# A change to a kernel

A Trainium2 kernel in raw Bass. Each change is traced through the code before it is run; then its result is given, and at the end why.

## The inputs

From the reference program:

~~~python
kernel_name = 'mk_adaln_d2_jaxref_r8_e8c1d2'
~~~

The reference program's inputs, by name, type and shape:

~~~text
L0_attn_x: float32 [8, 1024, 128]
L0_attn_W_in: float32 [128, 512]
L0_attn_conv_w: float32 [256, 1, 4]
L0_attn_conv_b: float32 [256]
L0_attn_W_x: float32 [256, 33]
L0_attn_W_dt: float32 [1, 256]
L0_attn_b_dt: float32 [256]
L0_attn_A_log: float32 [256, 16]
L0_attn_D_param: float32 [256]
L0_attn_W_out: float32 [256, 128]
L0_ffn_router_w: float32 [128, 8]
L0_ffn_w1: float32 [8, 128, 128]
L0_ffn_w2: float32 [8, 128, 128]
L0_ffn_shared_gate_up: float32 [128, 256]
L0_ffn_shared_down: float32 [128, 128]
L0_ffn_shared_gate_w: float32 [128, 1]
L0_c: float32 [8, 128]
L0_wmod: float32 [128, 768]
L1_attn_W_in: float32 [256, 128]
L1_attn_conv_w: float32 [128, 3]
L1_attn_W_x: float32 [96, 128]
L1_attn_W_dt: float32 [128, 64]
L1_attn_b_dt: float32 [128]
L1_attn_A_log: float32 [128, 16]
L1_attn_D_param: float32 [128]
L1_attn_W_C: float32 [128, 16]
L1_attn_W_out: float32 [128, 128]
L1_ffn_gate_w: float32 [8, 128]
L1_ffn_gate_b: float32 [8]
L1_ffn_expert_w: float32 [8, 128, 128]
L1_ffn_expert_b: float32 [8, 128]
L1_c: float32 [8, 128]
L1_wmod: float32 [128, 768]
~~~

## The kernel

This version passes the check below. Parts that the changes do not touch are left out, as marked.

~~~python
from contextlib import ExitStack
import concourse.bass as bass
from concourse import mybir
F32 = mybir.dt.float32
ALU = mybir.AluOpType
ACT = mybir.ActivationFunctionType
AX = mybir.AxisListType
P = 128
NB = 8
T = 1024
D = 128
DI = 256
NS = 16
NE = 8
R1 = 64
TILES = T // P
CH = 512
NC = T // CH
TPC = CH // P
H0 = DI // P
SHI = 4
SLO = NS // SHI
R = P // SLO
KPH = P // R
TAPS0 = 4
TAPS1 = 3
GATE_MIN = 0.25
EPS = 1e-5
MB = 3
HALF = KPH * SHI
S0 = KPH * H0 * NC * SHI
S1 = KPH * NC * SHI
KS0 = S0 // SHI
KS1 = S1 // SHI
# ... lines 35 to 37 left out
def adaln_blocks(nc, x_in, w, rows0_dram, rows1_dram, comb0_dram, comb1_dram, gates_dram, out):
    with ExitStack() as ctx:
        def sb(name, shape):
            return ctx.enter_context(nc.sbuf_tensor(name, shape, F32))
# ... lines 42 to 51 left out
        def at(s, t, n):
            return t * per[s.name] + n + 1
# ... lines 54 to 61 left out
        router = sb("router", [P, NE + 1])
# ... lines 63 to 73 stand in the diff
        w_out1 = sb("w_out1", [P, D])
        gate_w1 = sb("gate_w1", [P, NE])
# ... lines 76 to 90 left out
        mods = sb("mods", [P, 2, 6, NB])
# ... lines 92 to 100 left out
        stats = sb("stats", [P, TILES, 6])
        mean_var = sb("mean_var", [P, TILES, 2])
        var_eps = sb("var_eps", [P, TILES])
        rstd = sb("rstd", [P, TILES])
        shift = sb("shift", [P, TILES])
# ... lines 106 to 111 stand in the diff
        zs1 = sb("zs1", [P, T])
        conv0_bc = zs[:, 0, :].rearrange("p (k d) -> p k d", k=TAPS0)
        conv1_bc = zs[:, 1, 0:TAPS1 * D].rearrange("p (k d) -> p k d", k=TAPS1)
# ... lines 115 to 117 left out
        dt1 = sb("dt1", [P, T])
        dtx1 = sb("dtx1", [P, T])
        gate_tmp = dtx[:, 0, :]
# ... lines 121 to 126 stand in the diff
        da = sb("da", [P, DR, CH])
# ... lines 128 to 134 left out
        lg = sb("lg", [P, TILES, NE])
        ex = sb("ex", [P, TILES, NE])
# ... lines 137 to 143 left out
        combT = sb("combT", [NE + 1, T])
# ... lines 145 to 147 left out
        shared = sb("shared", [P, CH])
# ... lines 149 to 152 left out
        mm = ps("mm", [P, MB, CH])
        s_load = sem("s_load", False)
        s_const = sem("s_const", False)
        s_setup_pe = sem("s_setup_pe", False)
# ... lines 157 to 159 left out
        s_x = sem("s_x")
# ... lines 161 to 166 left out
        s_in = sem("s_in")
# ... lines 168 to 171 left out
        s_cmat = sem("s_cmat")
# ... lines 173 to 180 left out
        s_comb_row = [[sem(f"s_comb_row{f}{c}") for c in range(NC)] for f in range(2)]
# ... lines 182 to 189 left out
        s_hsum = sem("s_hsum")
        s_y1 = sem("s_y1")
        s_y2 = sem("s_y2")
        s_wg = sem("s_wg")
        s_out0 = sem("s_out0")
        s_xr0 = sem("s_xr0")
        s_cy = sem("s_cy")
        s_out1 = sem("s_out1")
        s_o1 = sem("s_o1")
        s_o1T = sem("s_o1T")
        s_xr2 = sem("s_xr2")
        s_lg = sem("s_lg")
        s_route = sem("s_route")
        s_ex = sem("s_ex")
        s_sg = sem("s_sg")
        s_combT = sem("s_combT")
        s_combT_act = sem("s_combT_act")
        s_crow = [sem(f"s_crow{i}") for i in range(3)]
        s_h1 = sem("s_h1")
# ... lines 209 to 211 left out
        s_hws = sem("s_hws")
        s_hwu = sem("s_hwu")
        s_hw1 = sem("s_hw1")
        s_ffn = sem("s_ffn")
# ... lines 216 to 336 stand in the diff
        for c in range(NC):
            s = S0 + 12 * c
            plan(MOE1, "pe", s + 1, "bias1", c)
            for e in range(NE):
                r = s + 1 + (5 * e) // 4
                plan(MOE1, "pool", r, "hw1", c, e)
                plan(MOE1, "pe", r + 1, "second1", c, e)
                plan(MOE1, "sp", r - 4 if c or e > 2 else s - 8, "comb_rep", NC * EXP0 + c * NE + e)
# ... lines 345 to 362 stand in the diff
            n = step + AHEAD[engine]
            n = min(max(n, -1), S0 - 1 if stage == IN1 else STEPS - 1)
# ... lines 365 to 451 left out
        def seq_slice(b):
            return slice(b, b + 1) if isinstance(b, int) else bass.ds(b, 1)
# ... lines 454 to 464 left out
        def bank_use(piece, args):
# ... lines 466 to 473 left out
            if piece == "cmat":
                return ("cmat", args[0]), s_cmat, args[0] + 1
            if piece in ("dtpre1", "dtpre0"):
# ... lines 477 to 485 stand in the diff
                return (("h1", c, e),) + freed
            if piece == "second0" and args[1] == 0:
                return ("acc", 0, args[0]), s_ffn, args[0] + 1
            if piece == "bias1":
                return ("acc", 1, args[0]), s_ffn, NC + args[0] + 1
# ... lines 491 to 499 stand in the diff
        for n in range(-1, STEPS):
# ... lines 501 to 510 left out
        before = {}
# ... lines 512 to 528 left out
        loads = [
            (w_in0[:], w["w_in0"]), (conv0_bc, w["conv0"].partition_broadcast(P)), (conv_b0[:], w["conv_b0"]),
# ... lines 531 to 538 stand in the diff
        N_LOAD = 16 * len(loads)
        @block.sync
        def _(sp_):
            for dst, src in loads:
                sp_.dma_start(dst, src).then_inc(s_load, 16)
# ... lines 544 to 549 left out
            def wait_all(*pairs):
                pairs = [(s, value(v)) for s, v in pairs]
                for s, v in pairs:
                    sp_.wait_ge(s, v)
# ... lines 554 to 570 left out
            def gate_load(t, g):
# ... lines 572 to 574 left out
                dst = gate_b[:, g - 1:g, :] if g else gate_a[:]
                sp_.dma_start(dst, gates_dram[g, seq_slice(t - LAG[stage]), :].partition_broadcast(P)
                              ).then_inc(s_gate[g], 16)
            def fill_b(t, lay, c):
# ... lines 579 to 591 left out
            def rows(t, lay):
                if lay:
                    wait_all((s_xdbl_act, at(s_xdbl_act, t, NC)), (s_brep[1][0], at(s_brep[1][0], t, 0)),
                             (s_brep[1][1], at(s_brep[1][1], t, 0)))
                    sp_.dma_start(rows1_dram, xdbl[0:NS, :]).then_inc(s_rows[1], 16)
                else:
                    wait_all((s_xdbl_act, at(s_xdbl_act, t, 2 * NC)), (s_brep[0][0], at(s_brep[0][0], t, 0)),
                             (s_brep[0][1], at(s_brep[0][1], t, 16 * SLO)), (s_crep, at(s_crep, t, 0)))
# ... lines 600 to 607 stand in the diff
                old = n - 3
                if old < 0:
                    used, v = s_hw1, 0
                elif old >= NC * EXP0:
                    used, v = s_hw1, old - NC * EXP0 + 1
                elif old % EXP0 == NE:
                    used, v = s_hws, old // EXP0 + 1
                else:
                    used, v = s_hw, old // EXP0 * NE + old % EXP0 + 1
# ... lines 617 to 623 stand in the diff
                return v if c is None else v[:, TPC * c:TPC * c + TPC, :]
            def keep_x(t, c):
                wait_all((s_xr1, at(s_xr1, t, c + 1)), (s_x, at(s_x, t, 0)))
                v = slice(TPC * c, TPC * c + TPC)
                sp_.dma_start(xr0[:, v, :], xa[:, v, :]).then_inc(s_keep[c], 16)
            def load_x(t):
                wait_all((s_keep[0], at(s_keep[0], t, 16)), (s_keep[1], at(s_keep[1], t, 16)), (s_xn, at(s_xn, t, 0)))
                sp_.dma_start(xa[:], tiles(x_in, t, None)).then_inc(s_x, 16)
# ... lines 632 to 656 left out
        def _(pool):
            for s in counted:
                pool.sem_inc(s, 1)
            pool.memset(ident[:], 0.0).then_inc(s_const, 1)
            pool.memset(rep[:], 0.0).then_inc(s_const, 1)
            pool.memset(state_sum[:], 0.0).then_inc(s_const, 1)
            pool.memset(eps8[:], EPS).then_inc(s_const, 1)
            pool.memset(neg_half[:], -0.5).then_inc(s_const, 1)
# ... lines 665 to 673 stand in the diff
            n += 1
            for k in range(KPH):
                v = rep[:, k, :].rearrange("p (a r) -> p a r", a=SLO)
                pool.affine_select(out=v, in_=v, compare_op=ALU.not_equal, fill=1.0, base=-R * k,
                                   pattern=[[0, SLO], [-1, R]], channel_multiplier=1).then_inc(s_const, 1)
            n += KPH
            for a in range(SLO):
                pool.wait_ge(s_const, n)
# ... lines 682 to 705 left out
            def dtx_0(t, c, m):
# ... lines 707 to 709 left out
                pool.wait_ge(s_in_act, at(s_in_act, t, IN_0["xs", c, m] + 1))
                pool.tensor_tensor(dtx[:, m, v], dt[:, m, v], xs[:, m, v], ALU.mult).then_inc(s_dtx, 1)
            def dtx_1(t, c):
                v = slice(CH * c, CH * c + CH)
                pool.wait_ge(s_dt, at(s_dt, t, c + 1))
                pool.wait_ge(s_in_act, at(s_in_act, t, IN_1["xs", c] + 1))
# ... lines 716 to 724 stand in the diff
                pool.wait_ge(s_crow[n % 3], at(s_crow[n % 3], t, 16 * (n // 3 + 1)))
                pool.wait_ge(s_sh, at(s_sh, t, c + 1))
                pool.wait_ge(s_hwu, at(s_hwu, t, n - 1))
                pool.tensor_tensor(hw[:, NE % 2, :], shared[:], comb_rep[:, n % 3, :], ALU.mult).then_inc(s_hws, 1)
            def hw1(t, c, e):
                n = NC * EXP0 + NE * c + e
                pool.wait_ge(s_crow[n % 3], at(s_crow[n % 3], t, 16 * (n // 3 + 1)))
                pool.wait_ge(s_hwu, at(s_hwu, t, n - (e > 0)))
                pool.tensor_tensor(hw[:, e % 2, :], comb_rep[:, n % 3, :], hTb[:, 3 + CH * c:3 + CH * c + CH],
                                   ALU.mult).then_inc(s_hw1, 1)
            def moe_sum(t, f, c):
# ... lines 736 to 742 stand in the diff
            do = {"w_gate": w_gate, "rstd": rstd_, "dtx0": dtx_0, "dtx1": dtx_1, "y_gated": y_gated, "hws": hws, "hw1": hw1,
                  "moe_sum": moe_sum}
# ... lines 745 to 766 left out
        def _(act):
# ... lines 768 to 773 left out
            def norm(t, pos, c):
                src = {N_MOE0: xr0, N_MOE1: xr2, N_IN1: xr1, N_IN0: xa}[pos]
                act.wait_ge(s_rstd, at(s_rstd, t, 4 * pos + 4))
                act.wait_ge(s_xnT, at(s_xnT, t, NC * pos))
                for i in range(TPC * c, TPC * c + TPC):
                    ins = act.activation(xn[:, i, :], src[:, i, :], ACT.Identity, bias=shift[:, i:i + 1],
                                         scale=rstd[:, i:i + 1])
                ins.then_inc(s_xn, 1)
# ... lines 782 to 795 stand in the diff
                idx = IN_0[what, c, m]
# ... lines 797 to 803 stand in the diff
                act.activation(dst, bank_of(("in", idx)), ACT.Silu, bias=conv_b0[:, m:m + 1] if what == "xs" else 0.0
                               ).then_inc(s_in_act, 1)
            def silu1(t, what, c):
# ... lines 807 to 815 stand in the diff
                act.wait_ge(s_xdbl, at(s_xdbl, t, NC + c + 1))
                act.wait_ge(s_rows[1], at(s_rows[1], t, 16))
                act.copy(xdbl[:, CH * c:CH * c + CH], bank_of(("xdbl", NC + c))[0:1 + 2 * NS, :]).then_inc(s_xdbl_act, 1)
            def xdbl_1(t, c):
# ... lines 820 to 822 left out
# ... lines 823 to 829 stand in the diff
# ... lines 830 to 832 left out
            def relu_abs0(t, c, m):
                act.wait_ge(s_dtxrep, at(s_dtxrep, t, KS0))
                for s in s_dtrep:
                    act.wait_ge(s, at(s, t, KS0 // 2 * SLO * 16))
                v = slice(CH * c, CH * c + CH)
                relu_abs(t, NC + c * H0 + m, dtx[:, m, v], dt[:, m, v], b_dt0[:, m:m + 1])
            def relu_abs1(t, c):
# ... lines 840 to 844 left out
            def soft(t, lay):
# ... lines 846 to 848 left out
                act.activation(v, v, ACT.Exp, scale=-1.0).then_inc(s_soft, 1)
# ... lines 850 to 867 stand in the diff
                act.wait_ge(s_h1, at(s_h1, t, c * (NE + 2) + e + 1))
# ... lines 869 to 900 left out
        def _(dve):
# ... lines 902 to 930 left out
            for g in range(3):
                for q in range(2):
                    dve.wait_ge(s_setup_pe, 4 + 2 * g + q)
                    dve.tensor_copy(gates[:, g, NB // 2 * q:NB // 2 * q + NB // 2, :].rearrange("p b d -> p (b d)"),
                                    mm[:, q, :]).then_inc(s_setup, 1)
# ... lines 936 to 938 left out
# ... lines 939 to 945 stand in the diff
                    ins = dve.bn_stats(stats[:, i, :], src[:, i, :])
# ... lines 947 to 955 left out
            def step0(t, c, m):
# ... lines 957 to 959 left out
            def step1(t, c):
# ... lines 961 to 964 left out
            def hw0(t, c, e):
# ... lines 966 to 976 left out
            def scale(t, f, c):
                dve.wait_ge(s_hwu, at(s_hwu, t, NC * EXP0 + NE * (c + 1) if f else EXP0 * (c + 1)))
                dve.wait_ge(s_gate[1 + f], at(s_gate[1 + f], t, 16))
                dve.wait_ge(s_xr1, at(s_xr1, t, NC if f else c))
# ... lines 981 to 983 left out
            def y_sum0(t, i):
# ... lines 985 to 991 stand in the diff
                dve.wait_ge(s_out0, at(s_out0, t, c + 1))
                dve.wait_ge(s_keep[c], at(s_keep[c], t, 16))
                v = slice(TPC * c, TPC * c + TPC)
                dve.tensor_tensor(xr0[:, v, :], xr0[:, v, :],
# ... lines 996 to 1020 stand in the diff
            route_step = [0]
            def done(ins):
                ins.then_inc(s_route, 1)
                route_step[0] += 1
            def need(t):
                dve.wait_ge(s_route, at(s_route, t, route_step[0]))
# ... lines 1027 to 1036 stand in the diff
                    need(t)
                    done(dve.tensor_tensor(lg[:], v[:, :, 0:NE], bc(mx[:]), ALU.subtract))
# ... lines 1039 to 1045 left out
            def largest(t, dst):
# ... lines 1047 to 1053 left out
                done(dve.tensor_reduce(mx[:], key[:], AX.X, ALU.max))
# ... lines 1055 to 1063 stand in the diff
                need(t)
# ... lines 1065 to 1071 stand in the diff
                largest(t, pick2)
# ... lines 1073 to 1075 left out
                dve.wait_ge(s_combT, at(s_combT, t, 0))
                done(dve.tensor_tensor(comb[:, :, 0:NE], pick1[:], pr[:], ALU.mult))
                if f == 0:
                    dve.wait_ge(s_sg, at(s_sg, t, 1))
# ... lines 1080 to 1086 stand in the diff
                  "route_second": route_second}
# ... lines 1088 to 1141 left out
        def _(pe):
            pe.wait_ge(s_load, N_LOAD)
            pe.wait_ge(s_setup_act, 1)
            for lay in range(2):
                for j in range(6):
# ... lines 1147 to 1154 stand in the diff
                    for i in range(NB // 2):
# ... lines 1156 to 1158 left out
                    ins.then_inc(s_setup_pe, 1)
            pe.wait_ge(s_setup, N_SETUP)
            pe.wait_ge(s_const, N_CONST)
            def xnT(t, pos, c):
# ... lines 1163 to 1200 left out
            def cmat(t, c):
                v = claim(pe, t, ("cmat", c))
                pe.matmul(v, w_cx1[:], xs1[:, CH * c:CH * c + CH], start=True, stop=True).then_inc(s_cpe, 1)
            def dtpre0(t, c, m):
# ... lines 1205 to 1208 left out
            def dtpre1(t, c):
# ... lines 1210 to 1216 stand in the diff
                    ins = pe.matmul(v[:, width * i:width * (i + 1)], hT[:, 3 + P * i:3 + P * i + P], wr[:],
                                    start=True, stop=True)
# ... lines 1219 to 1232 stand in the diff
                    pe.wait_ge(s_hw, at(s_hw, t, NE * c + e + 1))
                else:
                    pe.wait_ge(s_hws, at(s_hws, t, c + 1))
                for i in range(TPC):
                    ins = pe.matmul(acc[:, D * i:D * i + D], hw[:, e % 2, P * i:P * i + P], w2[:, e, :],
                                    start=(e == 0 and i == 0), stop=(e == NE), skip_group_check=True)
# ... lines 1239 to 1245 stand in the diff
            def second1(t, c, e):
                acc = bank_of(("acc", 1, c))
                pe.wait_ge(s_hw1, at(s_hw1, t, NE * c + e + 1))
# ... lines 1249 to 1251 left out
                ins.then_inc(s_hwu, 1)
            def out0(t, c):
                pe.wait_ge(s_wg, at(s_wg, t, 1))
                pe.wait_ge(s_y2, at(s_y2, t, H0 * (c + 1)))
                v = claim(pe, t, ("out0", c))
                for i in range(TPC):
                    for m in range(H0):
                        ins = pe.matmul(v[:, D * i:D * i + D], y2[:, m, P * i:P * i + P], w_out0g[:, m, :],
# ... lines 1260 to 1270 stand in the diff
                ins.then_inc(s_o1T, 1)
            do = {"xnT": xnT, "in0": in0, "in1": in1, "xdbl0": xdbl_0, "xdbl1": xdbl_1, "cmat": cmat, "dtpre0": dtpre0,
                  "dtpre1": dtpre1, "lg": lg_, "combT": combT_, "h1": h1_, "second0": second0, "bias1": bias1,
                  "second1": second1, "out0": out0, "out1": out1, "out1_T": out1_T}
            def replicate(t, j):
                lay1 = j >= KS0
                kn = KPH if lay1 else H0 * KPH
                c, k = (j - (KS0 if lay1 else 0)) // kn, (j - (KS0 if lay1 else 0)) % kn
                m = k // KPH
                pe.wait_ge(s_dtx, at(s_dtx, t, c + 1) if lay1 else at(s_dtx, t - 1, NC + c * H0 + m + 1))
                pe.wait_ge(s_u, at(s_u, t, SHI * max(j - 1, 0)))
                src = dtx1 if lay1 else dtx[:, m, :]
                pe.matmul(dtx_rep[:, j % 2, :], rep[:, k % KPH, :], src[:, CH * c:CH * c + CH],
                          start=True, stop=True).then_inc(s_dtxrep, 1)
            def state_sums(t, n):
                j, i = n // SHI, n % SHI
                kk, half = j % KPH, j // KPH
# ... lines 1288 to 1290 left out
                else:
# ... lines 1292 to 1298 stand in the diff
                so_far = {}
                for n in range(-1, STEPS):
                    stage = SCAN0 if n < S0 else SCAN1
# ... lines 1302 to 1314 stand in the diff
                        else:
# ... lines 1316 to 1383 left out
~~~

## The check

Each version is built for the chip and then run in the instruction-level simulator with its race detector on. The run must end, and the outputs must be finite and agree with the reference within bounds. A version can fail by a data race, a semaphore race, a deadlock, NaN or inf, wrong values, a read of memory that it has not written, or a refusal by the build. The simulator fills memory that was never written with NaN and refuses most reads of bytes that still belong to an earlier tile.

## Change 1, to the kernel above

~~~diff
--- before.py
+++ after.py
@@ -63,11 +63,7 @@
         w1 = sb("w1", [P, NE + 2, P])
         w2 = sb("w2", [P, NE + 1, D])
         w_in1 = sb("w_in1", [P, 2 * D])
-        w_x1dt = sb("w_x1dt", [R1, D])
         w_x1b = sb("w_x1b", [P, NS])
-        w_x1c = sb("w_x1c", [NS, D])
-        w_dt1 = sb("w_dt1", [R1, D])
-        w_c1 = sb("w_c1", [NS, D])
         b_dt1 = sb("b_dt1", [P, 1])
         a_log1 = sb("a_log1", [P, KPH, SHI])
         d1 = sb("d1", [P, 1])
@@ -106,6 +102,7 @@
         xn = sb("xn", [P, TILES, D])
         hTa = sb("hTa", [P, T + 4])
         hTb = sb("hTb", [P, T + 4])
+        hTc = sb("hTc", [P, T + 4])
         xs = sb("xs", [P, H0, T])
         zs = sb("zs", [P, H0, T])
         xs1 = sb("xs1", [P, T])
@@ -121,6 +118,9 @@
         b_rep = sb("b_rep", [P, NC, SHI, CH])
         c_rep = sb("c_rep", [P, SHI, T])
         w_mod = b_rep[:].rearrange("p c s t -> p (c s t)")[:, 0:2 * 6 * D].rearrange("p (l d) -> p l d", l=2)
+        low_rank = b_rep[:].rearrange("p c s t -> p (c s t)")[:, 2 * 6 * D:2 * 6 * D + 4 * D]
+        w_x1dt, w_dt1 = low_rank[0:R1, 0:D], low_rank[0:R1, D:2 * D]
+        w_x1c, w_c1 = low_rank[0:NS, 2 * D:3 * D], low_rank[0:NS, 3 * D:4 * D]
         gates = c_rep[:].rearrange("p s t -> p (s t)")[:, 0:3 * NB * D].rearrange("p (g b d) -> p g b d", g=3, b=NB)
         dt_rep = sb("dt_rep", [P, 2, CH])
         carry = sb("carry", [P, H0 * KPH, SHI])
@@ -216,121 +216,129 @@
         s_xr1 = sem("s_xr1")
         s_xo = sem("s_xo")
         s_store = [sem(f"s_store{c}") for c in range(NC)]
-        N_CONST = 8 + NE + 1 + KPH + SLO + TAPS0 + TAPS1
+        N_CONST = 9 + NE + 1 + KPH + SLO + TAPS0 + TAPS1
         N_COPIED = 6
         N_MODS = N_COPIED + 4 + 4
         N_SETUP = N_MODS + 3 * 2 + 3 * 4
-        IN0, SCAN0, MOE0, IN1, SCAN1, MOE1 = "in0", "scan0", "moe0", "in1", "scan1", "moe1"
-        LAG = {IN0: 0, SCAN0: 1, MOE0: 2, IN1: 2, SCAN1: 2, MOE1: 3}
+        IN0, SCAN0, ROUTE0, MOE0, IN1, SCAN1, TAIL1, MOE1 = \
+            "in0", "scan0", "route0", "moe0", "in1", "scan1", "tail1", "moe1"
+        LAG = {IN0: 0, SCAN0: 1, ROUTE0: 1, MOE0: 2, IN1: 2, SCAN1: 2, TAIL1: 3, MOE1: 3}
         STEPS = S0 + S1
-        N_MOE0, N_MOE1, N_IN1, N_IN0 = range(4)
-        NORM_MODS = {N_MOE0: (0, 3, MOE0), N_MOE1: (1, 3, MOE1), N_IN1: (1, 0, IN1), N_IN0: (0, 0, IN0)}
+        N_MOE1, N_IN1, N_IN0, N_MOE0 = range(4)
+        NORM_MODS = {N_MOE0: (0, 3, ROUTE0), N_MOE1: (1, 3, MOE1), N_IN1: (1, 0, IN1), N_IN0: (0, 0, IN0)}
         IN_1 = {("xs", c): c for c in range(NC)} | {("zs", c): NC + c for c in range(NC)}
         IN_0 = {("xs", c, m): 2 * NC + 2 * H0 * c + m for c in range(NC) for m in range(H0)} | \
                {("zs", c, m): 2 * NC + 2 * H0 * c + H0 + m for c in range(NC) for m in range(H0)}
         N_ROUTE = (21, 19)
+        ROUTE_FIRST = (N_ROUTE[1], 0)
+        ROUTE_ORDER = (1, 0)
         EXP0 = NE + 1
-        def pair_step(k):
-            return 13 + 3 * k + (k >= 1) + 2 * (k >= 8)
+        END1 = {NC - 1: 0} | {c: c + 1 for c in range(NC - 1)}
+        Y0 = 1
         PLAN = []
         def plan(stage, engine, step, piece, *args):
             PLAN.append((step, stage, engine, piece, args))
-        def plan_norm(stage, pos, at_step):
-            plan(stage, "dve", at_step, "stats", pos)
-            plan(stage, "pool", at_step + 1, "rstd", pos)
+        def plan_norm(stage, pos, steps):
+            plan(stage, "dve", steps[0], "stats", pos)
+            plan(stage, "pool", steps[1], "rstd", pos)
             for c in range(NC):
-                plan(stage, "act", at_step + 3, "norm", pos, c)
-                plan(stage, "pe", at_step + 4, "xnT", pos, c)
-                plan(stage, "act", at_step + 5, "hT", pos, c)
-        def plan_router(stage, f, at_step):
-            plan(stage, "pe", at_step, "lg", f)
-            plan(stage, "dve", at_step + 1, "route_max", f)
-            plan(stage, "act", at_step + 2, "ex", f)
-            plan(stage, "dve", at_step + 3, "route_first", f)
-            plan(stage, "dve", at_step + 4, "route_second", f)
+                plan(stage, "act", steps[2], "norm", pos, c)
+                plan(stage, "pe", steps[3], "xnT", pos, c)
+                plan(stage, "act", steps[4], "hT", pos, c)
+        def plan_router(stage, f, steps):
+            plan(stage, "pe", steps[0], "lg", f)
+            plan(stage, "dve", steps[1], "route_max", f)
+            plan(stage, "act", steps[2], "ex", f)
+            plan(stage, "dve", steps[3], "route_first", f)
+            plan(stage, "dve", steps[4], "route_second", f)
             for c in range(NC):
-                plan(stage, "pe", at_step + 5, "combT", f, c)
-                plan(stage, "act", at_step + 5, "combT", f, c)
+                plan(stage, "pe", steps[5], "combT", f, c)
+                plan(stage, "act", steps[6], "combT", f, c)
+                plan(stage, "sp", steps[6], "comb_store", f, c)
+        def plan_end1(stage, c, steps):
+            plan(stage, "dve", steps[0], "y_sum1", c)
+            plan(stage, "pe", steps[1], "out1", c)
+            plan(stage, "dve", steps[2], "gate1", c)
+            plan(stage, "pe", steps[3], "out1_T", c)
+            plan(stage, "dve", steps[4], "residual1", c)
+        plan_end1(TAIL1, NC - 1, (-1, 0, 1, 2, 3))
+        for c in range(NC - 1):
+            o = S0 + HALF * (c + 1)
+            plan_end1(SCAN1, c, (o + 2, o + 6, o + 7, o + 10, o + 11))
         plan(SCAN0, "sp", 0, "gate_load", 0)
         plan(SCAN0, "sp", 0, "fill_b", 0, 1)
         plan(MOE0, "sp", 0, "gate_load", 1)
         plan(MOE1, "sp", 0, "gate_load", 2)
-        plan_norm(MOE0, N_MOE0, 0)
         plan(SCAN0, "pool", 4, "w_gate")
-        plan_norm(MOE1, N_MOE1, 2)
-        plan_router(MOE0, 0, 6)
-        plan_router(MOE1, 1, 11)
-        for c in range(NC):
-            plan(MOE1, "sp", 17, "comb_store", 1, c)
-        for c in range(NC):
-            plan(MOE0, "sp", 11, "comb_store", 0, c)
         for c in range(NC):
             for p in range((NE + 2) // 2):
-                s = pair_step(c * (NE + 2) // 2 + p)
+                s = 4 * (c * (NE + 2) // 2 + p)
                 for e in (2 * p, 2 * p + 1):
                     plan(MOE0, "pe", s, "h1", c, e)
                     if e < EXP0:
                         plan(MOE0, "act", s + 1, "silu_h", c, e)
                     if e < NE:
-                        plan(MOE0, "dve", s + 2, "hw0", c, e)
-                        plan(MOE0, "pe", s + 3, "second0", c, e)
+                        plan(MOE0, "dve", s + 3, "hw0", c, e)
+                        plan(MOE0, "pe", s + 4, "second0", c, e)
                     if e < EXP0:
                         n = c * EXP0 + e - 3
                         cc, ee = n // EXP0, n % EXP0
-                        r = 11 if n < 0 else pair_step(cc * (NE + 2) // 2 + ee // 2) + 2 + (ee == NE)
+                        r = 0 if n < 0 else 4 * (cc * (NE + 2) // 2 + ee // 2) + 3 + (ee == NE)
                         plan(MOE0, "sp", r, "comb_rep", c * EXP0 + e)
-            plan(MOE0, "dve", s + 2, "shared", c)
-            plan(MOE0, "pool", s + 3, "hws", c)
-            plan(MOE0, "pe", s + 4, "second0", c, NE)
-            plan(MOE0, "dve", s + 5, "scale", 0, c)
-            plan(MOE0, "pool", s + 6, "moe_sum", 0, c)
-            plan(SCAN0, "sp", s + 6, "keep_x", c)
-        plan(IN0, "sp", s + 7, "load_x")
-        plan_norm(IN1, N_IN1, s + 7)
-        o = s + 13
+            plan(MOE0, "dve", s + 3, "shared", c)
+            plan(MOE0, "pool", s + 4, "hws", c)
+            plan(MOE0, "pe", s + 5, "second0", c, NE)
+            plan(MOE0, "dve", s + 7, "scale", 0, c)
+            plan(MOE0, "pool", s + 8, "moe_sum", 0, c)
+            plan(SCAN0, "sp", s + 8, "keep_x", c)
+        plan(IN0, "sp", s + 9, "load_x")
+        plan_norm(MOE1, N_MOE1, (35, 37, 39, 42, 43))
+        plan_router(MOE1, 1, (44, 45, 46, 47, 48, 49, 49))
+        plan_norm(IN1, N_IN1, (45, 46, 48, 50, 51))
         for c in range(NC):
-            plan(IN1, "pe", o, "in1", "xs", c)
-            plan(IN1, "act", o + 1, "silu1", "xs", c)
+            plan(IN1, "pe", 52, "in1", "xs", c)
+            plan(IN1, "act", 53, "silu1", "xs", c)
         for c in range(NC):
-            plan(IN1, "pe", o + 2, "in1", "zs", c)
-            plan(IN1, "act", o + 2, "silu1", "zs", c)
+            plan(IN1, "pe", 54, "in1", "zs", c)
+            plan(IN1, "act", 55, "silu1", "zs", c)
         for c in range(NC):
-            plan(IN1, "pe", o + 3, "xdbl1", c)
-            plan(IN1, "act", o + 3, "xdbl1", c)
+            plan(IN1, "pe", 56, "xdbl1", c)
+            plan(IN1, "act", 57, "xdbl1", c)
         for c in range(NC):
-            plan(IN1, "pe", o + 4, "dtpre1", c)
-            plan(IN1, "act", o + 4, "relu_abs1", c)
-        plan(IN1, "act", o + 5, "soft", 1)
+            plan(IN1, "pe", 58, "dtpre1", c)
+            plan(IN1, "act", 58, "relu_abs1", c)
+        plan(IN1, "act", 59, "soft", 1)
         for c in range(NC):
-            plan(IN1, "pe", o + 5, "cmat", c)
-            plan(IN1, "act", o + 5, "cmat", c)
-            plan(IN1, "dve", o + 6, "step1", c)
-            plan(IN1, "pool", o + 7, "dtx1", c)
-        plan(IN1, "sp", o, "rows", 1)
-        plan(IN1, "sp", o, "fill_b", 1, 0)
+            plan(IN1, "pe", 60, "cmat", c)
+            plan(IN1, "act", 60, "cmat", c)
+            plan(IN1, "dve", 61, "step1", c)
+            plan(IN1, "pool", 62, "dtx1", c)
+        plan(IN1, "sp", 55, "rows", 1)
+        plan(IN1, "sp", 55, "fill_b", 1, 0)
         plan(SCAN1, "sp", S0, "fill_b", 1, 1)
-        plan_norm(IN0, N_IN0, S0 - 5)
+        plan_norm(IN0, N_IN0, (54, 56, 58, 62, 63))
         for c in range(NC):
-            o = S0 + 1 + 7 * c
+            o = S0 + 1 + 8 * c
             for m in range(H0):
-                plan(IN0, "pe", o, "in0", "xs", c, m)
-                plan(IN0, "act", o + 2, "silu0", "xs", c, m)
+                plan(IN0, "pe", o + 2 * m, "in0", "xs", c, m)
+                plan(IN0, "act", o + 4, "silu0", "xs", c, m)
             for m in range(H0):
-                plan(IN0, "pe", o + 3, "in0", "zs", c, m)
-                plan(IN0, "act", o + 4, "silu0", "zs", c, m)
-        o = S0 + 13
+                plan(IN0, "pe", o + 5, "in0", "zs", c, m)
+                plan(IN0, "act", o + 6, "silu0", "zs", c, m)
+        o = S0 + 18
         for c in range(NC):
             plan(IN0, "pe", o, "xdbl0", c)
             plan(IN0, "act", o + 1, "xdbl0", c)
         for c in range(NC):
             for m in range(H0):
-                plan(IN0, "pe", o + 2 + 2 * c, "dtpre0", c, m)
-                plan(IN0, "act", o + 3 + 2 * c, "relu_abs0", c, m)
-        plan(IN0, "act", o + 6, "soft", 0)
+                r = S0 + (20, 22, 24, 24)[c * H0 + m]
+                plan(IN0, "pe", r, "dtpre0", c, m)
+                plan(IN0, "act", r + 1, "relu_abs0", c, m)
+        plan(IN0, "act", S0 + 26, "soft", 0)
         for c in range(NC):
             for m in range(H0):
-                plan(IN0, "dve", o + 7 + 2 * c + m, "step0", c, m)
-                plan(IN0, "pool", o + 8 + 2 * c + m, "dtx0", c, m)
+                plan(IN0, "dve", S0 + 27 + c, "step0", c, m)
+                plan(IN0, "pool", S0 + 28 + c, "dtx0", c, m)
         plan(IN0, "sp", o + 2, "rows", 0)
         plan(IN0, "sp", o + 2, "fill_c")
         plan(IN0, "sp", S0 + HALF + 4, "fill_b", 0, 0)
@@ -345,18 +353,14 @@
             plan(MOE1, "dve", s + 12, "scale", 1, c)
             plan(MOE1, "pool", s + 13, "moe_sum", 1, c)
             plan(MOE1, "sp", s + 13, "store", c)
+        plan_norm(ROUTE0, N_MOE0, (74, 75, 77, 80, 81))
+        plan_router(ROUTE0, 0, (84, 85, 86, 87, 89, 92, 93))
         for i in range(NC * H0):
             plan(SCAN0, "dve", HALF * (i + 1) + 3, "y_sum0", i)
             plan(SCAN0, "pool", HALF * (i + 1) + 4, "y_gated", i)
-        for c in range(NC):
-            plan(SCAN0, "pe", H0 * HALF * (c + 1) + 6, "out0", c)
-            plan(SCAN0, "dve", H0 * HALF * (c + 1) + 7, "residual0", c)
-            o = S0 + HALF * (c + 1)
-            plan(SCAN1, "dve", o + 2, "y_sum1", c)
-            plan(SCAN1, "pe", o + 3, "out1", c)
-            plan(SCAN1, "dve", o + 5, "gate1", c)
-            plan(SCAN1, "pe", o + 6, "out1_T", c)
-            plan(SCAN1, "dve", o + 8, "residual1", c)
+        for c, o in enumerate((40, 72)):
+            plan(SCAN0, "pe", o, "out0", c)
+            plan(SCAN0, "dve", o + 1, "residual0", c)
         AHEAD = {"dve": 0, "act": DR - 1, "pool": -1, "pe": -2, "sp": 2 * SHI}
         beside = {}
         for step, stage, engine, piece, args in sorted(PLAN, key=lambda p: p[0]):
@@ -477,9 +481,9 @@
                 idx = args[0] if piece == "dtpre1" else NC + args[0] * H0 + args[1]
                 return ("dtpre", idx), s_pre, 2 * (idx + 1)
             if piece == "lg":
-                return ("lg",) + args, s_route, N_ROUTE[0] + 1 if args[0] else 3
+                return ("lg",) + args, s_route, ROUTE_FIRST[args[0]] + (1 if args[0] else 3)
             if piece == "combT":
-                return ("combT",) + args, s_combT_act, NC * args[0] + args[1] + 1
+                return ("combT",) + args, s_combT_act, NC * ROUTE_ORDER[args[0]] + args[1] + 1
             if piece == "h1":
                 c, e = args
                 freed = (s_hw, NE * c + e + 1) if e < NE else (s_h1a, EXP0 * (c + 1)) if e == NE else (s_sh, c + 1)
@@ -491,9 +495,9 @@
             if piece == "out0":
                 return ("out0", args[0]), s_xr0, args[0] + 1
             if piece == "out1":
-                return ("out1", args[0]), s_o1, args[0] + 1
+                return ("out1", args[0]), s_o1, END1[args[0]] + 1
             if piece == "out1_T":
-                return ("o1T", args[0]), s_xr2, args[0] + 1
+                return ("o1T", args[0]), s_xr2, END1[args[0]] + 1
             return None
         uses = []
         last = {}
@@ -531,8 +535,8 @@
             (w_x0[:], w["w_x0"]), (w_dt0[:], w["w_dt0"]), (b_dt0[:], w["b_dt0"]), (a_log0[:], w["a_log0"]),
             (d0[:], w["d0"]), (w_out0[:], w["w_out0"]), (router[:], w["router"]), (w1[:], w["w1"]),
             (w2[:], w["w2"]), (w_in1[:], w["w_in1"]), (conv1_bc, w["conv1"].partition_broadcast(P)),
-            (w_x1dt[:], w["w_x1dt"]), (w_x1b[:], w["w_x1b"]), (w_x1c[:], w["w_x1c"]), (w_dt1[:], w["w_dt1"]),
-            (w_c1[:], w["w_c1"]), (b_dt1[:], w["b_dt1"]), (a_log1[:], w["a_log1"]), (d1[:], w["d1"]),
+            (w_x1dt, w["w_x1dt"]), (w_x1b[:], w["w_x1b"]), (w_x1c, w["w_x1c"]), (w_dt1, w["w_dt1"]),
+            (w_c1, w["w_c1"]), (b_dt1[:], w["b_dt1"]), (a_log1[:], w["a_log1"]), (d1[:], w["d1"]),
             (w_out1[:], w["w_out1"]), (gate_w1[:], w["gate_w1"]), (gate_b1[:], w["gate_b1"].partition_broadcast(P)),
             (w_e1[:], w["w_e1"]), (b_e1[:], w["b_e1"]), (c_t[:], w["c_t"]), (w_mod, w["w_mod"]),
         ]
@@ -600,8 +604,8 @@
                     sp_.dma_start(rows0_dram, xdbl[:]).then_inc(s_rows[0], 16)
             def comb_store(t, f, c):
                 cols = slice(CH * c, CH * c + CH)
-                k = NC * f + c + 1
-                wait_all((s_combT_act, at(s_combT_act, t, k)), (s_hw1, at(s_hw1, t, 0)))
+                k = NC * ROUTE_ORDER[f] + c + 1
+                wait_all((s_combT_act, at(s_combT_act, t, k)), (s_hw1, at(s_hw1, t, 0)) if f else (s_hws, at(s_hws, t, NC)))
                 dst, src = (comb1_dram, combT[0:NE, cols]) if f else (comb0_dram, combT[:, cols])
                 sp_.dma_start(dst[:, cols], src).then_inc(s_comb_row[f][c], 16)
             def comb_rep_row(t, n):
@@ -617,7 +621,7 @@
                 f = n >= NC * EXP0
                 c, e = divmod(n - NC * EXP0, NE) if f else divmod(n, EXP0)
                 src = (comb1_dram if f else comb0_dram)[e:e + 1, CH * c:CH * c + CH]
-                wait_all((used, at(used, t, v)), (s_comb_row[f][c], at(s_comb_row[f][c], t, 16)))
+                wait_all((used, at(used, t, v)), (s_comb_row[f][c], at(s_comb_row[f][c], t, 16 if f else 0)))
                 sp_.dma_start(comb_rep[:, n % 3:n % 3 + 1, :], src.partition_broadcast(P)).then_inc(s_crow[n % 3], 16)
             def tiles(dram, b, c):
                 v = dram[seq_slice(b), :, :].rearrange("o (i p) d -> (o p) i d", p=P)
@@ -665,9 +669,10 @@
             pool.memset(neg_one[:], -1.0).then_inc(s_const, 1)
             pool.memset(hTa[:], 0.0).then_inc(s_const, 1)
             pool.memset(hTb[:], 0.0).then_inc(s_const, 1)
+            pool.memset(hTc[:], 0.0).then_inc(s_const, 1)
             for e in range(NE):
                 pool.memset(rev[:, e:e + 1], float(NE - e)).then_inc(s_const, 1)
-            n = 8 + NE
+            n = 9 + NE
             pool.wait_ge(s_const, n)
             pool.affine_select(out=ident[:], in_=ident[:], compare_op=ALU.not_equal, fill=1.0, base=0,
                                pattern=[[-1, P]], channel_multiplier=1).then_inc(s_const, 1)
@@ -716,9 +721,9 @@
                 pool.tensor_tensor(dtx1[:, v], dt1[:, v], xs1[:, v], ALU.mult).then_inc(s_dtx, 1)
             def y_gated(t, i):
                 c, m = i // H0, i % H0
-                pool.wait_ge(s_y1, at(s_y1, t, i + 1))
+                pool.wait_ge(s_y1, at(s_y1, t, Y0 + i + 1))
                 pool.wait_ge(s_out0, at(s_out0, t, c))
-                pool.wait_ge(s_o1T, at(s_o1T, t, 0))
+                pool.wait_ge(s_o1T, at(s_o1T, t, 1))
                 pool.tensor_tensor(y2[:, m, :], y1[:], zs[:, m, CH * c:CH * c + CH], ALU.mult).then_inc(s_y2, 1)
             def hws(t, c):
                 n = c * EXP0 + NE
@@ -736,7 +741,7 @@
                 pool.wait_ge(s_ffn, at(s_ffn, t, NC * f + c + 1))
                 v = slice(TPC * c, TPC * c + TPC)
                 if f == 0:
-                    pool.wait_ge(s_xr2, at(s_xr2, t, 0))
+                    pool.wait_ge(s_xr2, at(s_xr2, t, 1))
                     pool.tensor_tensor(xr1[:, v, :], xr0[:, v, :], ffn[:], ALU.add).then_inc(s_xr1, 1)
                 else:
                     pool.tensor_tensor(xr2[:, v, :], xr2[:, v, :], ffn[:], ALU.add).then_inc(s_xo, 1)
@@ -782,14 +787,14 @@
             def hT_(t, pos, c):
                 lay, j, stage = NORM_MODS[pos]
                 seq = seq_slice(t - LAG[stage])
-                used, n = {N_MOE0: (s_in, 0), N_MOE1: (s_hw1, 0), N_IN1: (s_h1, NC * (NE + 2)), N_IN0: (s_in, len(IN_1))}[pos]
+                used, n = {N_MOE0: (s_h1, NC * (NE + 2)), N_MOE1: (s_hw1, 0), N_IN1: (s_in, 0), N_IN0: (s_in, len(IN_1))}[pos]
                 there, free = at(s_xnT, t, NC * pos + c + 1), at(used, t, n)
                 if not isinstance(t, int):
                     there, free = act.compute_val(there), act.compute_val(free)
                 act.wait_ge(s_setup, N_SETUP)
                 act.wait_ge(s_xnT, there)
                 act.wait_ge(used, free)
-                dst = hTb if pos == N_MOE1 else hTa
+                dst = {N_MOE0: hTc, N_MOE1: hTb}.get(pos, hTa)
                 act.activation(dst[:, 3 + CH * c:3 + CH * c + CH], bank_of(("norm", pos, c)), ACT.Identity,
                                bias=mods[:, lay, j, seq], scale=mods[:, lay, j + 1, seq]).then_inc(s_hT, 1)
             def silu0(t, what, c, m):
@@ -797,7 +802,7 @@
                 i = c * H0 + m
                 act.wait_ge(s_in, at(s_in, t, idx + 1))
                 if what == "xs":
-                    act.wait_ge(s_y1, at(s_y1, t, i + 1))
+                    act.wait_ge(s_y1, at(s_y1, t, Y0 + i + 1))
                 else:
                     act.wait_ge(s_y2, at(s_y2, t, i + 1))
                 dst = (xs if what == "xs" else zs)[:, m, CH * c:CH * c + CH]
@@ -807,9 +812,9 @@
                 idx = IN_1[what, c]
                 act.wait_ge(s_in, at(s_in, t, idx + 1))
                 if what == "xs":
-                    act.wait_ge(s_y1, at(s_y1, t, 0))
+                    act.wait_ge(s_y1, at(s_y1, t, 1))
                 else:
-                    act.wait_ge(s_o1, at(s_o1, t, 0))
+                    act.wait_ge(s_o1, at(s_o1, t, 1))
                 dst = (xs1 if what == "xs" else zs1)[:, CH * c:CH * c + CH]
                 act.activation(dst, bank_of(("in", idx)), ACT.Silu).then_inc(s_in_act, 1)
             def xdbl_0(t, c):
@@ -823,7 +828,7 @@
                 act.copy(xdbl[0:NS, CH * c:CH * c + CH], bank_of(("xdbl", c))[0:NS, :]).then_inc(s_xdbl_act, 1)
             def cmat(t, c):
                 act.wait_ge(s_cpe, at(s_cpe, t, c + 1))
-                act.wait_ge(s_cy, at(s_cy, t, 0))
+                act.wait_ge(s_cy, at(s_cy, t, 1))
                 act.copy(c_mat[:, CH * c:CH * c + CH], bank_of(("cmat", c))).then_inc(s_cmat, 1)
             def relu_abs(t, i, relu_to, abs_to, bias):
                 act.wait_ge(s_dtpre, at(s_dtpre, t, i + 1))
@@ -850,18 +855,16 @@
                 act.wait_ge(s_soft, at(s_soft, t, base + 1))
                 act.activation(v, v, ACT.Ln, bias=1.0).then_inc(s_soft, 1)
             def ex_(t, f):
-                act.wait_ge(s_route, at(s_route, t, N_ROUTE[0] * f + (3 if f else 2)))
+                act.wait_ge(s_route, at(s_route, t, ROUTE_FIRST[f] + (3 if f else 2)))
                 act.activation(ex[:], lg[:], ACT.Exp).then_inc(s_ex, 1)
                 if f == 0:
-                    act.wait_ge(s_route, at(s_route, t, 3))
+                    act.wait_ge(s_route, at(s_route, t, ROUTE_FIRST[0] + 3))
                     act.activation(sg[:], sg[:], ACT.Exp, scale=-1.0).then_inc(s_sg, 1)
             def combT_(t, f, c):
-                act.wait_ge(s_combT, at(s_combT, t, NC * f + c + 1))
-                if f == 0:
-                    act.wait_ge(s_hwu, at(s_hwu, t, 0))
-                else:
-                    for s in s_comb_row[0]:
-                        act.wait_ge(s, at(s, t, 16))
+                act.wait_ge(s_combT, at(s_combT, t, NC * ROUTE_ORDER[f] + c + 1))
+                for s in s_comb_row[1 - f]:
+                    act.wait_ge(s, at(s, t, 0 if f else 16))
+                act.wait_ge(s_hwu, at(s_hwu, t, 0 if f else NC * EXP0 + NE * (NC - 1) + 1))
                 k = NE if f else NE + 1
                 act.copy(combT[0:k, CH * c:CH * c + CH], bank_of(("combT", f, c))[0:k, :]).then_inc(s_combT_act, 1)
             def silu_h(t, c, e):
@@ -939,7 +942,7 @@
             assert n == N_SETUP
             def stats_(t, pos):
                 src = {N_MOE0: xr0, N_MOE1: xr2, N_IN1: xr1, N_IN0: xa}[pos]
-                s_src, n_src = {N_MOE0: (s_xr0, 0), N_MOE1: (s_xr2, 0), N_IN1: (s_xr1, NC), N_IN0: (s_x, 16)}[pos]
+                s_src, n_src = {N_MOE0: (s_xr0, NC), N_MOE1: (s_xr2, 1), N_IN1: (s_xr1, NC), N_IN0: (s_x, 16)}[pos]
                 dve.wait_ge(s_src, at(s_src, t, n_src))
                 dve.wait_ge(s_xn, at(s_xn, t, NC * pos))
                 for i in range(TILES):
@@ -985,7 +988,7 @@
                 c, m = i // H0, i % H0
                 dve.wait_ge(s_hsum, at(s_hsum, t, HALF * (i + 1)))
                 dve.wait_ge(s_y2, at(s_y2, t, i))
-                dve.wait_ge(s_out1, at(s_out1, t, 0))
+                dve.wait_ge(s_out1, at(s_out1, t, 1))
                 dve.scalar_tensor_tensor(out=y1[:], in0=xs[:, m, CH * c:CH * c + CH], scalar=d0[:, m:m + 1],
                                          in1=ysum[:], op0=ALU.mult, op1=ALU.add).then_inc(s_y1, 1)
             def residual0(t, c):
@@ -996,25 +999,28 @@
                                   bank_of(("out0", c)).rearrange("p (i d) -> p i d", i=TPC), ALU.add
                                   ).then_inc(s_xr0, 1)
             def y_sum1(t, c):
-                dve.wait_ge(s_hsum, at(s_hsum, t, S0 + HALF * (c + 1)))
-                dve.wait_ge(s_cmat, at(s_cmat, t, c + 1))
+                tail, k = c == NC - 1, END1[c]
+                dve.wait_ge(s_hsum, at(s_hsum, t, 0 if tail else S0 + HALF * (c + 1)))
+                dve.wait_ge(s_cmat, at(s_cmat, t, 0 if tail else c + 1))
                 dve.tensor_tensor(ysum[:], ysum[:], c_mat[:, CH * c:CH * c + CH], ALU.mult).then_inc(s_cy, 1)
-                dve.wait_ge(s_cy, at(s_cy, t, c + 1))
-                dve.wait_ge(s_out1, at(s_out1, t, c))
-                dve.wait_ge(s_y2, at(s_y2, t, NC * H0))
+                dve.wait_ge(s_cy, at(s_cy, t, k + 1))
+                dve.wait_ge(s_out1, at(s_out1, t, k))
+                dve.wait_ge(s_y2, at(s_y2, t, 0 if tail else NC * H0))
                 dve.scalar_tensor_tensor(out=y1[:], in0=xs1[:, CH * c:CH * c + CH], scalar=d1[:, 0:1],
                                          in1=ysum[:], op0=ALU.mult, op1=ALU.add).then_inc(s_y1, 1)
             def gate1(t, c):
-                dve.wait_ge(s_out1, at(s_out1, t, c + 1))
-                dve.wait_ge(s_out0, at(s_out0, t, NC))
-                dve.wait_ge(s_o1T, at(s_o1T, t, c))
+                tail, k = c == NC - 1, END1[c]
+                dve.wait_ge(s_out1, at(s_out1, t, k + 1))
+                dve.wait_ge(s_out0, at(s_out0, t, 0 if tail else NC))
+                dve.wait_ge(s_o1T, at(s_o1T, t, k))
                 dve.scalar_tensor_tensor(out=y2[:, 0, :], in0=bank_of(("out1", c)),
-                                         scalar=mods[:, 1, 2, seq_slice(t - LAG[SCAN1])],
+                                         scalar=mods[:, 1, 2, seq_slice(t - LAG[TAIL1 if tail else SCAN1])],
                                          in1=zs1[:, CH * c:CH * c + CH], op0=ALU.mult, op1=ALU.mult
                                          ).then_inc(s_o1, 1)
             def residual1(t, c):
-                dve.wait_ge(s_o1T, at(s_o1T, t, c + 1))
-                dve.wait_ge(s_store[c], at(s_store[c], t, 16))
+                tail, k = c == NC - 1, END1[c]
+                dve.wait_ge(s_o1T, at(s_o1T, t, k + 1))
+                dve.wait_ge(s_store[c], at(s_store[c], t, 0 if tail else 16))
                 v = slice(TPC * c, TPC * c + TPC)
                 dve.tensor_tensor(xr2[:, v, :], xr1[:, v, :], bank_of(("o1T", c)).rearrange("p (i d) -> p i d", i=TPC),
                                   ALU.add).then_inc(s_xr2, 1)
@@ -1027,10 +1033,10 @@
             def bc(v):
                 return v.unsqueeze(2).to_broadcast([P, TILES, NE])
             def route_max(t, f):
-                route_step[0] = N_ROUTE[0] * f
+                route_step[0] = ROUTE_FIRST[f]
                 width = NE if f else NE + 1
                 v = bank_of(("lg", f))[:, 0:TILES * width].rearrange("p (i e) -> p i e", i=TILES)
-                dve.wait_ge(s_lg, at(s_lg, t, f + 1))
+                dve.wait_ge(s_lg, at(s_lg, t, ROUTE_ORDER[f] + 1))
                 need(t)
                 if f == 0:
                     done(dve.tensor_reduce(mx[:], v[:, :, 0:NE], AX.X, ALU.max))
@@ -1055,9 +1061,9 @@
                 need(t)
                 done(dve.tensor_tensor(dst[:], key[:], bc(mx[:]), ALU.is_equal))
             def route_first(t, f):
-                route_step[0] = N_ROUTE[0] * f + 3
+                route_step[0] = ROUTE_FIRST[f] + 3
                 need(t)
-                dve.wait_ge(s_ex, at(s_ex, t, f + 1))
+                dve.wait_ge(s_ex, at(s_ex, t, ROUTE_ORDER[f] + 1))
                 done(dve.tensor_reduce(mx[:], ex[:], AX.X, ALU.add))
                 need(t)
                 done(dve.reciprocal(mx[:], mx[:]))
@@ -1065,7 +1071,7 @@
                 done(dve.tensor_tensor(pr[:], ex[:], bc(mx[:]), ALU.mult))
                 largest(t, pick1)
             def route_second(t, f):
-                route_step[0] = N_ROUTE[0] * f + 11
+                route_step[0] = ROUTE_FIRST[f] + 11
                 comb = comb1 if f else comb0
                 need(t)
                 done(dve.scalar_tensor_tensor(out=ex[:], in0=pick1[:], scalar=-4.0, in1=ex[:], op0=ALU.mult, op1=ALU.add))
@@ -1080,7 +1086,7 @@
                     done(dve.tensor_scalar(sg[:], sg[:], 1.0, None, ALU.add))
                     need(t)
                     done(dve.reciprocal(comb[:, :, NE], sg[:]))
-                assert route_step[0] == sum(N_ROUTE[:f + 1]), route_step
+                assert route_step[0] == ROUTE_FIRST[f] + N_ROUTE[f], route_step
             do = {"stats": stats_, "step0": step0, "step1": step1, "hw0": hw0, "shared": shared_,
                   "scale": scale, "y_sum0": y_sum0, "residual0": residual0, "y_sum1": y_sum1, "gate1": gate1,
                   "residual1": residual1, "route_max": route_max, "route_first": route_first,
@@ -1147,8 +1153,8 @@
                     ins = pe.matmul(mm[:, lay, NB * j:NB * j + NB], w_mod[:, lay, D * j:D * j + D], silu_c[:, lay, :],
                                     start=True, stop=True)
                 ins.then_inc(s_setup_pe, 1)
-            pe.matmul(mm[:, 2, 0:D], w_x1dt[:], w_dt1[:], start=True, stop=True)
-            pe.matmul(mm[:, 2, D:2 * D], w_x1c[:], w_c1[:], start=True, stop=True).then_inc(s_setup_pe, 1)
+            pe.matmul(mm[:, 2, 0:D], w_x1dt, w_dt1, start=True, stop=True)
+            pe.matmul(mm[:, 2, D:2 * D], w_x1c, w_c1, start=True, stop=True).then_inc(s_setup_pe, 1)
             for g, (lay, j) in enumerate(((0, 2), (0, 5), (1, 5))):
                 for q in range(2):
                     pe.wait_ge(s_setup, N_MODS + 2 * (g - 1) + q + 1 if g else N_COPIED)
@@ -1210,7 +1216,7 @@
                 v = claim(pe, t, ("dtpre", c))
                 pe.matmul(v, w_dtx1[:], xs1[:, CH * c:CH * c + CH], start=True, stop=True).then_inc(s_dtpre, 1)
             def lg_(t, f):
-                hT, wr, width = (hTb, gate_w1, NE) if f else (hTa, router, NE + 1)
+                hT, wr, width = (hTb, gate_w1, NE) if f else (hTc, router, NE + 1)
                 pe.wait_ge(s_hT, at(s_hT, t, NC * (N_MOE1 if f else N_MOE0) + NC))
                 v = claim(pe, t, ("lg", f))
                 for i in range(TILES):
@@ -1219,14 +1225,14 @@
                 ins.then_inc(s_lg, 1)
             def combT_(t, f, c):
                 comb, width = (comb1, NE) if f else (comb0, NE + 1)
-                pe.wait_ge(s_route, at(s_route, t, sum(N_ROUTE[:f + 1])))
+                pe.wait_ge(s_route, at(s_route, t, ROUTE_FIRST[f] + N_ROUTE[f]))
                 v = claim(pe, t, ("combT", f, c))
                 for i in range(TPC):
                     ins = pe.transpose(v[0:width, P * i:P * i + P], comb[:, TPC * c + i, 0:width], ident[:])
                 ins.then_inc(s_combT, 1)
             def h1_(t, c, e):
                 v = claim(pe, t, ("h1", c, e))
-                pe.matmul(v, w1[:, e, :], hTa[:, 3 + CH * c:3 + CH * c + CH], start=True, stop=True).then_inc(s_h1, 1)
+                pe.matmul(v, w1[:, e, :], hTc[:, 3 + CH * c:3 + CH * c + CH], start=True, stop=True).then_inc(s_h1, 1)
             def second0(t, c, e):
                 acc = claim(pe, t, ("acc", 0, c)) if e == 0 else bank_of(("acc", 0, c))
                 if e < NE:
@@ -1239,7 +1245,7 @@
                 ins.then_inc(s_hwu, 1)
             def bias1(t, c):
                 acc = claim(pe, t, ("acc", 1, c))
-                pe.wait_ge(s_combT_act, at(s_combT_act, t, NC + c + 1))
+                pe.wait_ge(s_combT_act, at(s_combT_act, t, c + 1))
                 for i in range(TPC):
                     pe.matmul(acc[:, D * i:D * i + D], combT[0:NE, CH * c + P * i:CH * c + P * i + P], b_e1[:],
                               start=(i == 0), stop=False, skip_group_check=True)
@@ -1260,11 +1266,11 @@
                                         start=(m == 0), stop=(m == H0 - 1))
                 ins.then_inc(s_out0, 1)
             def out1(t, c):
-                pe.wait_ge(s_y1, at(s_y1, t, NC * H0 + c + 1))
+                pe.wait_ge(s_y1, at(s_y1, t, 1 if c == NC - 1 else Y0 + NC * H0 + c + 1))
                 v = claim(pe, t, ("out1", c))
                 pe.matmul(v, w_out1[:], y1[:], start=True, stop=True).then_inc(s_out1, 1)
             def out1_T(t, c):
-                pe.wait_ge(s_o1, at(s_o1, t, c + 1))
+                pe.wait_ge(s_o1, at(s_o1, t, END1[c] + 1))
                 v = claim(pe, t, ("o1T", c))
                 for i in range(TPC):
                     ins = pe.transpose(v[:, D * i:D * i + D], y2[:, 0, P * i:P * i + P], ident[:])
@@ -1292,7 +1298,7 @@
                     pe.wait_ge(s_scan, at(s_scan, t, n + 1))
                     src = h[:, n % HR, :]
                 if kk == 0 and i == 0:
-                    pe.wait_ge(s_y1, at(s_y1, t, half))
+                    pe.wait_ge(s_y1, at(s_y1, t, half + 1))
                 pe.matmul(ysum[R * kk:R * kk + R, :], state_sum[:], src, start=(i == 0), stop=(i == SHI - 1)
                           ).then_inc(s_hsum, 1)
             def one_pass(t, have):
@@ -1302,13 +1308,14 @@
                     if n in (0, S0):
                         if stage in have:
                             replicate(t, n // SHI)
+                            replicate(t, n // SHI + 1)
                         else:
                             stand_in(pe, t, so_far, "pe", stage, ())
                         add_up(so_far, "pe", stage, ())
                     if n >= 0 and stage in have:
-                        if n % SHI == 0 and n + SHI not in (S0, STEPS):
-                            replicate(t, n // SHI + 1)
                         state_sums(t, n)
+                        if n % SHI == SHI // 2 and n // SHI + 2 not in (KS0, KS0 + 1, KS0 + KS1, KS0 + KS1 + 1):
+                            replicate(t, n // SHI + 2)
                     for of, piece, args in pieces("pe", n):
                         if of in have:
                             do[piece](t, *args)
~~~

### Trace

1. Hunks in order.
- SBUF: four low-rank weights leave their own tensors and become slices of `b_rep`; `hTc` [P, T+4] is added.
- Constants: `N_CONST` 8→9; new stages ROUTE0 (lag 1) and TAIL1 (lag 3); norm order MOE1, IN1, IN0, MOE0; `ROUTE_FIRST`, `ROUTE_ORDER`, `END1`, `Y0`; most steps replanned.
- `bank_use`: thresholds of lg, combT, out1, out1_T.
- Loads, `comb_store` and `comb_rep_row` waits; memset of `hTc`.
- `y_gated`, `moe_sum`, `hT_`, `silu0`, `silu1`, `cmat`, `ex_`, ACT `combT_`: new counts.
- DVE: `stats_`, `y_sum0`, `y_sum1`, `gate1`, `residual1`, routing counts.
- PE: low-rank matmuls, `lg_`, `combT_`, `h1_` on `hTc`, `bias1`, `out1`, `out1_T`, `state_sums`, and `replicate` two blocks ahead.

2. Numbers: R=32, KPH=4, H0=2, NC=2, SHI=4, so S0=64, S1=32, STEPS=96, HALF=16, KS0=16, KS1=8.

3. Is the alias in bounds, and are its bytes written and kept? `b_rep` has 2·4·512 = 4096 floats per partition; `w_mod` takes 0..1535, `low_rank` 1536..2047. The loads write the slices under the new names and PE waits `N_LOAD`. A first fill of `b_rep` takes rows made from `xdbl`, which descend from `hT_`, and that waits `act.wait_ge(s_setup, N_SETUP)`, after the low-rank products. K is 64 and 16 from partition 0, as before. The inner lines of `fill_b` are left out, but the printed data chain orders it.

4. Space: `hTc` adds 4112 bytes and four 512-byte tensors go, net +2064 per partition. The total cannot be formed, since several tensor lines are left out.

5. `hTc` constants: memsets are ident, rep, state_sum, eps8, neg_half, neg_one, hTa, hTb, hTc = 9, then NE; `n = 9 + NE` agrees with `N_CONST`.

6. `s_y1` per pass: tail 1, then `y_sum0` 2..5, then `y_sum1(0)` 6. `out1` waits 1 for the tail and Y0+4+0+1 = 6 for c=0. `state_sums` waits half+1: half 0 needs 1 (tail has read `ysum`), half 4 needs 5, half 5 needs 6. Each is the read preceding the overwrite.

7. Could the tail lose its inputs, now that it runs in the next pass? `ysum` is held by `half + 1`. `c_mat` is held by `s_cy ≥ 1`, `xs1` by `s_y1 ≥ 1`, `zs1` by `s_o1 ≥ 1`. `xr1` is held by `s_xr2 ≥ 1` in `moe_sum`. Those increments come from the tail's own readers, so all five buffers survive.

8. `y1` and `y2`: the tail has k=0, so `s_out1` and `s_y2` at 0 mean the whole previous pass. `y_sum0(0)` then waits `s_out1 ≥ 1`, `y_gated` waits `s_o1T ≥ 1`. For c=0, k=1: `s_out1 ≥ 1`, `s_y2 ≥ 4`, `s_o1T ≥ 1`, `s_out0 ≥ 2`. No overwrite precedes its reader.

9. Sequence numbers: `residual1(0)` in pass t−1 (lag 2) and the tail in pass t (lag 3) both give sequence t−3, as MOE1 in pass t does. ROUTE0 in pass t−1 and MOE0 in pass t both give t−2. Consistent.

10. Router counts: f=1 occupies 0..18 of `s_route`, f=0 occupies 19..39, total 40. `ex_` waits 3 for f=1 and 21 for f=0; lg is freed at 1 and 22. `ROUTE_ORDER` gives f=1 → 0, f=0 → 1; `bias1` waits c+1, the f=1 counts. In the plan f=1 (44–49) precedes f=0 (84–93).

11. Does `combT` for f=0 overwrite what `bias1` still reads? It waits `s_hwu` ≥ 18+8+1 = 27. PE increments run second0 18, second1 c=0 to 26, and 27 follows `bias1(1)`. TensorE matmuls complete in program order, as the Trainium skill's TensorE page states, so both biases are finished. The f=1 DRAM store is awaited too by `s_comb_row[1]` at 16.

12. Could the new `comb0_dram` store race with the DMA of row 16? `s_hws` at `NC` covers that row through `s_sh`: `shared(1)` stands behind `hw0(1,7)` on DVE. The store also waits `s_combT_act`, which follows `s_hwu ≥ 27`, hence all 18 `second0` and `hw0(1,7)`, which consumed it. In the next pass `comb_rep_row` waits `s_comb_row[0][c]` at 0, the earlier store's full count; the DMA page says only the full count means the data landed.

13. `hTc`: `hT_` waits `s_h1` 20 = 2·10, all of this pass's h1. `h1_` has no wait on `s_hT`. The writer is covered by `lg_` of f=0 earlier on PE, which waits count 8, the last norm. Then `hTa` for IN1 waits `s_in` at 0, all in0 of the earlier pass; IN0 waits 4.

14. Norm order: act steps 39, 48, 58, 77 follow positions 0..3, and rstd 37, 46, 56, 75 likewise. `stats` of MOE0 waits `s_xr0` NC; residual0 stands at step 73, stats at 74.

15. `replicate`: j=0,1 at n=0, then at n=2 block 2, which waits `s_u ≥ 4`, the end of block 0, whose bank it takes. Mid: n=30, j=9, waits u 32. Last of the layer: n=54, j=15; n=58 and 62 are skipped. At n=64 blocks 16 and 17 wait 60 and 64. Ends: n=86 gives 23; 90 and 94 are skipped. Each block appears once.

16. Can that wait lock? At PE n=4j+2 it wants u(4j+3). Pieces on other engines at that point need PE pieces planned earlier, for example `hw0` at DVE s+3 against h1 on PE at s−2. The lines that make u are left out; no printed line gives a cycle.

17. Banks: at the pass start out1 and two h1 fill three; out1_T needs gate1, which it waits for anyway, and the later `h1(0,3)` at worst needs residual1 at DVE 3. With acc held at 65–88, pairs such as in0 xs (65, 67) and zs (70) are released by silu at 69 and 71; out0 at 72 by residual0 at 73; lg at 84 by route_max at 85. The claim order itself is in unseen lines, yet these releases precede the next claims.

18. Weighing: no fault was found. The riskiest new access is the reuse of `combT` and `comb0_dram` by ROUTE0 at the end of a pass, closed by `act.wait_ge(s_hwu, at(s_hwu, t, 0 if f else NC * EXP0 + NE * (NC - 1) + 1))`. Remaining doubt is a slot deadlock among the three banks or unseen space. The forecast is a pass.

Verdict before the run: it passes the check (chance of passing: 77 in 100).

### Result

The version passed the check.

## Why change 1 passed

A near version deadlocked:

~~~text
DeadlockException: Deadlock detected!
simulate(): machine quiescent with 9 timeline(s) still parked — deadlock:
  Core 0: PE waits for DVE, DVE waits for PE.
  The program has branches, so an instruction said to be still to come may never run.
  Core 0: PE is stuck at I-13535 (Matmult, kernel.py:1302): s_y1 (Sem148) is 18 and must be >= 19. DVE I-8402 (TensorScalarPtr, kernel.py:1009) would add 1, but comes 9 instructions after I-8386, where DVE is stuck; 24 more instructions would add to it.
[cut]
~~~

From that version to this one:

~~~diff
--- before.py
+++ after.py
@@ -265,5 +265,5 @@
         for c in range(NC - 1):
             o = S0 + HALF * (c + 1)
-            plan_end1(SCAN1, c, (o + 5, o + 6, o + 7, o + 10, o + 11))
+            plan_end1(SCAN1, c, (o + 2, o + 6, o + 7, o + 10, o + 11))
         plan(SCAN0, "sp", 0, "gate_load", 0)
         plan(SCAN0, "sp", 0, "fill_b", 0, 1)
@@ -1246,5 +1246,5 @@
             def bias1(t, c):
                 acc = claim(pe, t, ("acc", 1, c))
-                pe.wait_ge(s_combT_act, at(s_combT_act, t, NC + c + 1))
+                pe.wait_ge(s_combT_act, at(s_combT_act, t, c + 1))
                 for i in range(TPC):
                     pe.matmul(acc[:, D * i:D * i + D], combT[0:NE, CH * c + P * i:CH * c + P * i + P], b_e1[:],
~~~

The place where the near version locked is the hand-over of `ysum` at block 20. In `state_sums`, n=80 (half 5) waits `pe.wait_ge(s_y1, at(s_y1, t, half + 1))`, count 6, which `y_sum1(0)` gives. That piece must come early enough in DVE's program that no DVE instruction before it needs PE's work at n=80 or later. `plan_end1(SCAN1, c, (o + 2, o + 6, o + 7, o + 10, o + 11))`, with o=80, puts it at 82; `y_sum0` keeps a like offset of 3.

The near version put it at 85. SCAN1 has lag 2, so it first really runs in pass 2. There s_y1 was 18 = 1 + 2·6 + 5, and PE needed 19, count 6. DVE was stuck nine instructions before the one that would add it, waiting for PE. DVE's own wait is likely for room in the scan's ring `h[:, n % HR, :]`; that code and `HR` are left out. The rule comes from the code: each engine runs its program in order.

The other differing line is a second fault. With `NC + c + 1`, `bias1(0)` would want the third copy, the f=0 one, whose transposes stand later on PE: a cycle from pass 3 on, not run. This version waits c + 1, matching `ROUTE_ORDER = (1, 0)`.

The trace in hindsight. The forecast was right. Step 6 recounted `s_y1` correctly (tail 1, `y_sum0` 2 to 5, `y_sum1(0)` 6) and so proved that `ysum` is read before its overwrite; step 10 closed `bias1`. The place where the near version locked was not tested: step 16 looked for a cycle only through `replicate`, and nothing set `y_sum1` at DVE 82 against PE's wait at n=80. Steps 3, 16 and 17 rested partly on left-out lines (`fill_b`, the makers of `u`, the claim order). The pass settles the doubts left in step 18: the build settles space, and the run settles a slot deadlock for the simulator, not for a chip.

To carry over. When a change raises a wait count or replans pieces on in-order engines, check besides the count that the incrementing piece stands early enough in its own engine's program that nothing ahead of it needs the waiting engine to get past that wait.
